# Rescheduling the PSUM copies that ScalarE interleaves with the exponentials of the attention step

A Trainium2 kernel in raw Bass, reviewed for correctness before it was run.

## The reference

~~~python
import numpy as np
import jax
import jax.numpy as jnp
def _softmax(x, axis=-1):
    return jax.nn.softmax(x, axis=axis)
def _gelu(x):
    return jax.nn.gelu(x, approximate=True)
def _silu(x):
    return jax.nn.silu(x)
def _sigmoid(x):
    return jax.nn.sigmoid(x)
def _layernorm(x, axis=-1, eps=1e-05):
    m = jnp.mean(x, axis=axis, keepdims=True)
    v = jnp.var(x, axis=axis, keepdims=True)
    return (x - m) / jnp.sqrt(v + eps)
def _scatter_add(tgt, idx, src, axis=0):
    return tgt.at[idx].add(src)
def _segment_sum(src, seg, n):
    return jax.ops.segment_sum(src, seg, n)
kernel_name = 'mk_macaron_d1_jaxref_r8_83ef56'
def setup_inputs(seed: int=0):
    np.random.seed(seed)
    _w = jnp.asarray
    def _L0_attn_setup():
        import jax, jax.numpy as jnp
        import numpy as np
        LN_EPS = 1e-05
        NUM_HEAD = 16
        key = jax.random.key(seed)
        ks = jax.random.split(key, 10)
        B, S, E = (2, 256, 128)
        sc = 0.02
        return {'x': jax.random.normal(ks[0], (B, S, E), jnp.float32), 'wq': jax.random.normal(ks[1], (E, E), jnp.float32) * sc, 'bq': jax.random.normal(ks[2], (E,), jnp.float32) * sc, 'wk': jax.random.normal(ks[3], (E, E), jnp.float32) * sc, 'bk': jax.random.normal(ks[4], (E,), jnp.float32) * sc, 'wv': jax.random.normal(ks[5], (E, E), jnp.float32) * sc, 'bv': jax.random.normal(ks[6], (E,), jnp.float32) * sc, 'wo': jax.random.normal(ks[7], (E, E), jnp.float32) * sc, 'bo': jax.random.normal(ks[8], (E,), jnp.float32) * sc, 'gamma': jnp.ones((E,), jnp.float32), 'beta': jnp.zeros((E,), jnp.float32)}
    _L0_attn_in = _L0_attn_setup()
    def _L0_ffn_setup():
        import jax, jax.numpy as jnp
        import numpy as np
        B, S, D = (1, 256, 128)
        E, K, F = (64, 8, 96)
        SF = 96
        C = 64
        ROUTED_SCALE = 1.0
        def _moe_forward(x, router_w, w_gate, w_up, w_down, ws_gate_up, ws_down):
            T = x.shape[0]
            logits = x.astype(jnp.float32) @ router_w.T
            probs = jax.nn.softmax(logits, axis=-1)
            topk_w, topk_ids = jax.lax.top_k(probs, K)
            topk_w = topk_w / jnp.sum(topk_w, axis=-1, keepdims=True)
            topk_w = topk_w.astype(x.dtype)
            N = T * K
            flat_e = topk_ids.reshape(-1)
            flat_w = topk_w.reshape(-1)
            tok = jnp.arange(N) // K
            onehot = flat_e[:, None] == jnp.arange(E)[None, :]
            pos = jnp.cumsum(onehot, axis=0)[jnp.arange(N), flat_e] - 1
            valid = pos < C
            idx = jnp.where(valid, flat_e * C + pos, E * C)
            x_buf = jnp.zeros((E * C + 1, x.shape[1]), x.dtype).at[idx].set(x[tok])
            xb = x_buf[:E * C].reshape(E, C, -1)
            g = jnp.einsum('ecd,edf->ecf', xb, w_gate)
            u = jnp.einsum('ecd,edf->ecf', xb, w_up)
            h = jax.nn.silu(g) * u
            y = jnp.einsum('ecf,efd->ecd', h, w_down).reshape(E * C, -1)
            safe = jnp.where(valid, idx, 0)
            contrib = y[safe] * (flat_w * valid.astype(flat_w.dtype))[:, None]
            routed = jax.ops.segment_sum(contrib, tok, num_segments=T)
            routed = routed * ROUTED_SCALE
            gu = x @ ws_gate_up
            sg, su = (gu[:, :SF], gu[:, SF:])
            shared = jax.nn.silu(sg) * su @ ws_down
            return routed + shared
        key = jax.random.key(seed)
        ks = jax.random.split(key, 7)
        w = 0.02
        return {'hidden_states': jax.random.normal(ks[0], (B, S, D), jnp.float32), 'router_w': jax.random.normal(ks[1], (E, D), jnp.float32) * w, 'w_gate': jax.random.normal(ks[2], (E, D, F), jnp.float32) * w, 'w_up': jax.random.normal(ks[3], (E, D, F), jnp.float32) * w, 'w_down': jax.random.normal(ks[4], (E, F, D), jnp.float32) * w, 'ws_gate_up': jax.random.normal(ks[5], (D, 2 * SF), jnp.float32) * w, 'ws_down': jax.random.normal(ks[6], (SF, D), jnp.float32) * w}
    _L0_ffn_in = _L0_ffn_setup()
    _d = {'L0_attn_x': _L0_attn_in['x'], 'L0_attn_wq': _L0_attn_in['wq'], 'L0_attn_bq': _L0_attn_in['bq'], 'L0_attn_wk': _L0_attn_in['wk'], 'L0_attn_bk': _L0_attn_in['bk'], 'L0_attn_wv': _L0_attn_in['wv'], 'L0_attn_bv': _L0_attn_in['bv'], 'L0_attn_wo': _L0_attn_in['wo'], 'L0_attn_bo': _L0_attn_in['bo'], 'L0_attn_gamma': _L0_attn_in['gamma'], 'L0_attn_beta': _L0_attn_in['beta'], 'L0_ffn_router_w': _L0_ffn_in['router_w'], 'L0_ffn_w_gate': _L0_ffn_in['w_gate'], 'L0_ffn_w_up': _L0_ffn_in['w_up'], 'L0_ffn_w_down': _L0_ffn_in['w_down'], 'L0_ffn_ws_gate_up': _L0_ffn_in['ws_gate_up'], 'L0_ffn_ws_down': _L0_ffn_in['ws_down']}
    _x0 = _d['L0_attn_x']
    _d['L0_attn_x'] = jax.random.normal(jax.random.fold_in(jax.random.key(seed), 1), (8, 512, 128), dtype=_x0.dtype)
    del _x0
    return _d
def reference(L0_attn_x, L0_attn_wq, L0_attn_bq, L0_attn_wk, L0_attn_bk, L0_attn_wv, L0_attn_bv, L0_attn_wo, L0_attn_bo, L0_attn_gamma, L0_attn_beta, L0_ffn_router_w, L0_ffn_w_gate, L0_ffn_w_up, L0_ffn_w_down, L0_ffn_ws_gate_up, L0_ffn_ws_down):
    def _L0_attn_ref(x, wq, bq, wk, bk, wv, bv, wo, bo, gamma, beta):
        import jax, jax.numpy as jnp
        import numpy as np
        LN_EPS = 1e-05
        NUM_HEAD = 16
        B, S, E = x.shape
        H = NUM_HEAD
        D = E // H
        Q = x @ wq + bq
        K = x @ wk + bk
        V = x @ wv + bv
        Q = Q.reshape(B * H, S, D)
        K = K.reshape(B * H, S, D)
        V = V.reshape(B * H, S, D)
        scores = jnp.einsum('bqd,bkd->bqk', Q, K) / jnp.sqrt(jnp.float32(D))
        attn = jax.nn.softmax(scores, axis=-1)
        ctx = jnp.einsum('bqk,bkd->bqd', attn, V)
        ctx = ctx.reshape(B, S, E)
        out = ctx @ wo + bo
        out = out + x
        mu = jnp.mean(out, axis=-1, keepdims=True)
        var = jnp.var(out, axis=-1, keepdims=True)
        out = (out - mu) * jax.lax.rsqrt(var + LN_EPS) * gamma + beta
        return out
    def _L0_ffn_ref(hidden_states, router_w, w_gate, w_up, w_down, ws_gate_up, ws_down):
        import jax, jax.numpy as jnp
        import numpy as np
        B, S, D = (1, 256, 128)
        E, K, F = (64, 8, 96)
        SF = 96
        C = 64
        ROUTED_SCALE = 1.0
        def _moe_forward(x, router_w, w_gate, w_up, w_down, ws_gate_up, ws_down):
            T = x.shape[0]
            logits = x.astype(jnp.float32) @ router_w.T
            probs = jax.nn.softmax(logits, axis=-1)
            topk_w, topk_ids = jax.lax.top_k(probs, K)
            topk_w = topk_w / jnp.sum(topk_w, axis=-1, keepdims=True)
            topk_w = topk_w.astype(x.dtype)
            N = T * K
            flat_e = topk_ids.reshape(-1)
            flat_w = topk_w.reshape(-1)
            tok = jnp.arange(N) // K
            onehot = flat_e[:, None] == jnp.arange(E)[None, :]
            pos = jnp.cumsum(onehot, axis=0)[jnp.arange(N), flat_e] - 1
            valid = pos < C
            idx = jnp.where(valid, flat_e * C + pos, E * C)
            x_buf = jnp.zeros((E * C + 1, x.shape[1]), x.dtype).at[idx].set(x[tok])
            xb = x_buf[:E * C].reshape(E, C, -1)
            g = jnp.einsum('ecd,edf->ecf', xb, w_gate)
            u = jnp.einsum('ecd,edf->ecf', xb, w_up)
            h = jax.nn.silu(g) * u
            y = jnp.einsum('ecf,efd->ecd', h, w_down).reshape(E * C, -1)
            safe = jnp.where(valid, idx, 0)
            contrib = y[safe] * (flat_w * valid.astype(flat_w.dtype))[:, None]
            routed = jax.ops.segment_sum(contrib, tok, num_segments=T)
            routed = routed * ROUTED_SCALE
            gu = x @ ws_gate_up
            sg, su = (gu[:, :SF], gu[:, SF:])
            shared = jax.nn.silu(sg) * su @ ws_down
            return routed + shared
        b, s, d = hidden_states.shape
        x = hidden_states.reshape(-1, d)
        out = _moe_forward(x, router_w, w_gate, w_up, w_down, ws_gate_up, ws_down)
        return out.reshape(b, s, d)
    x = L0_attn_x
    x = x + 0.5 * _L0_ffn_ref(_layernorm(x, axis=-1), L0_ffn_router_w, L0_ffn_w_gate, L0_ffn_w_up, L0_ffn_w_down, L0_ffn_ws_gate_up, L0_ffn_ws_down)
    x = x + _L0_attn_ref(_layernorm(x, axis=-1), L0_attn_wq, L0_attn_bq, L0_attn_wk, L0_attn_bk, L0_attn_wv, L0_attn_bv, L0_attn_wo, L0_attn_bo, L0_attn_gamma, L0_attn_beta)
    x = x + 0.5 * _L0_ffn_ref(_layernorm(x, axis=-1), L0_ffn_router_w, L0_ffn_w_gate, L0_ffn_w_up, L0_ffn_w_down, L0_ffn_ws_gate_up, L0_ffn_ws_down)
    return x
_drawn_inputs = setup_inputs
def setup_inputs(seed=0):
    import zlib
    import numpy as np
    out = dict(_drawn_inputs(seed))
    spreads = {'L0_attn_gamma': (1.0, 0.2), 'L0_attn_beta': (0.0, 0.1)}
    factors = {'L0_attn_wq': 8.0,
     'L0_attn_bq': 8.0,
     'L0_attn_wk': 8.0,
     'L0_attn_bk': 8.0,
     'L0_attn_wv': 8.0,
     'L0_attn_bv': 8.0,
     'L0_attn_wo': 8.0,
     'L0_attn_bo': 5.335,
     'L0_ffn_router_w': 8.0,
     'L0_ffn_w_gate': 8.0,
     'L0_ffn_w_up': 8.0,
     'L0_ffn_w_down': 8.0,
     'L0_ffn_ws_gate_up': 8.0,
     'L0_ffn_ws_down': 8.0}
    for name, (base, spread) in spreads.items():
        noise = np.random.default_rng([zlib.crc32(name.encode()), seed]).standard_normal(out[name].shape)
        drawn = base * np.exp(spread * noise) if base else spread * noise
        out[name] = jnp.asarray(drawn.astype(out[name].dtype))
    for name, factor in factors.items():
        out[name] = (out[name] * factor).astype(out[name].dtype)
    return out
~~~

## The kernel before

This version passed the check below.

Parts that the change does not touch are left out, as marked.

~~~python
from contextlib import ExitStack
import concourse.bass as bass
from concourse import mybir
F32 = mybir.dt.float32
BF16 = mybir.dt.bfloat16
U32 = mybir.dt.uint32
ALU = mybir.AluOpType
ACT = mybir.ActivationFunctionType
X = mybir.AxisListType.X
P = 128
def macaron_kernel(nc, x_in, wq, bq, wk, bk, wv, bv, wo, bo, gamma, beta,
                   router_w, w_gate, w_up, w_down, ws_gate_up, ws_down, out):
    B, S, D = x_in.shape
    T = B * S
    NT = T // P
    E, _, F = w_gate.shape
    K8, C = 8, 64
    NP2 = E // 2
    GT = 4
    NG = NT // GT
    NACC = 4
    ACC = T + C
    XW = D + E
    H, HD = 16, 8
    HS = S // H
    NH = P // HS
    NPART = 3
    NR = NPART * NPART * HD
    MR = P - 2
    SCALE = float(HD) ** -0.5
    LN_EPS = 1e-5
    NBUF = 4
    NPB = 8
    AW = 19072
    assert 2 * NACC == NPB and NH * HS == P and C * 2 == P and T % (P * GT) == 0
    x_rows = x_in.rearrange("b s d -> (b s) d")
    out_rows = out.rearrange("b s d -> (b s) d")
    xw_dram = [nc.dram_tensor(f"dispatch_rows{p}", [T, XW], F32, kind="Internal").ap() for p in range(2)]
    parts_dram = nc.dram_tensor("qk_parts", [4, 2 * NPART, P, P], BF16, kind="Internal").ap()
    ctx_dram = nc.dram_tensor("ctx", [4, P, 512], F32, kind="Internal").ap()
    acc_dram = [nc.dram_tensor(f"routed_sums{p}", [NACC * ACC, D], F32, kind="Internal").ap() for p in range(2)]
    with ExitStack() as ctx:
        def sb(name, shape, dt=F32):
            return ctx.enter_context(nc.sbuf_tensor(name, shape, dt))
        def sem(name):
            return ctx.enter_context(nc.semaphore(name))
        def wait(eng, s, value):
            if isinstance(s, Event):
                s, value = s.sem, value + s.base
            if isinstance(value, int) and value <= 0:
                return
            eng.wait_ge(s, value)
# ... lines 53 to 108 left out
        KT = carve(NT * E)
# ... lines 110 to 117 left out
        NGB = 16
# ... lines 119 to 122 left out
        NYB = 4
        y_r = [carve(D) for _ in range(NYB)]
        shh = [carve(GT * P) for _ in range(2)]
        QC = H * P
# ... lines 127 to 162 left out
        psum = ctx.enter_context(nc.psum_tensor("psum", [P, 8 * 512], F32))
# ... lines 164 to 265 left out
        def _(sp):
# ... lines 267 to 336 left out
            def attention():
# ... lines 338 to 356 left out
                def ctx_load(t, r):
                    wait_each(sp, (a_use, use("o", t - 2) + 1 if not isinstance(t, int) or t >= 2 else 0),
                              (a_cst, 16 * t + 16))
                    for k, dst in enumerate((num_r, den2_r)):
# ... lines 361 to 370 left out
                def step(n, r, end=NT):
                    mid = not isinstance(n, int)
                    if mid or n + 3 < end:
                        stack_load(n + 3, (r + 3) % NBUF)
                    if mid or n + 1 < end:
                        max_rows(n + 1, (r + 1) % NBUF)
                    if mid or n >= 1:
                        ctx_store(n - 1, (r - 1) % NBUF)
                    if mid or n + 4 < end:
                        stack_store(n + 4, r)
                    if mid or n >= 1:
                        ctx_load(n - 1, (r - 1) % NBUF)
                for n in range(NBUF):
# ... lines 384 to 396 left out
        def _(pool):
# ... lines 398 to 412 left out
            def ffn(f):
# ... lines 414 to 436 left out
                def shared_add(g, r):
                    wait(pool, f.shh, g + 2 if not isinstance(g, int) or g + 2 < NG else NG)
                    wait(pool, f.shy, g + 1)
                    xs = x_sb[:, bass.ds(g * GT, GT), :]
# ... lines 441 to 460 left out
                LEAD = 12
# ... lines 462 to 498 left out
            def center(t, r):
                xt = x_sb[:, bass.ds(t, 1), :].rearrange("p a d -> p (a d)")
                wait(pool, a_rs, 1 if isinstance(t, int) else 0)
                wait(pool, a_use, use("x", t - 2) + 1 if not isinstance(t, int) or t >= 2 else 0)
                pool.tensor_tensor(xn_r[r % 2], xt, mv[:, bass.ds(t, 1), 0].to_broadcast([P, D]), ALU.subtract)\
                    .then_inc(a_xc, 1)
# ... lines 505 to 510 left out
            def split(t, r):
                p1, p2, p3 = [part_r[r % 2].rearrange("p (qk c t) -> p c qk t", qk=2, c=3)[:, c] for c in range(3)]
                qk, res = [b[r % 2].rearrange("p (qk t) -> p qk t", qk=2) for b in (qk_r, res_r)]
                waits = [(a_read, use("q", t) + 1)]
                if not isinstance(t, int) or t >= 2:
                    waits.append((a_pst, 16 * (t - 1)))
                wait_apart(pool, *waits)
# ... lines 518 to 543 left out
        def _(dve):
# ... lines 545 to 674 left out
                        wait(dve, f.sca[1], 16 * (NP2 // 2))
                    ins = dve.memset(k_st[i][:, :], -1.0)
                ins.then_inc(s_kini, 1)
                dve.wait_ge(s_watt, 16 * 13)
                for i in range(2):
                    dve.tensor_copy(wqk_sb[:, i * D:(i + 1) * D].rearrange("k (d j) -> k d j", d=HD),
                                    wqk_raw[:, i * D:(i + 1) * D].rearrange("k (j d) -> k d j", d=HD)).then_inc(s_wqk, 1)
                for g in range(NG):
                    add(g, g % 2)
                    next_stats(g)
                    if g == 0:
                        variance(0, GT, a_stat, a_aggr, a_ve)
                    if g == 1:
                        inverse_std(0, GT, 1, a_sd, a_rs)
                    if g == 4:
                        dve.wait_ge(s_vini, 2)
                    if g in (4, 5, 6):
                        v_copy(g - 4, g - 4)
            def attention():
                variance(GT, NT, a_stat, a_aggr, a_ve)
                inverse_std(GT, NT, 2, a_sd, a_rs)
                def row_max(t, r, p):
                    dve.wait_ge(a_S, 8 * t + (p + 1))
                    src = psum[:, (p % 2) * 1024:(p % 2) * 1024 + 1024].rearrange("p (a k) -> p a k", a=2)
                    dve.tensor_reduce(mx_r[r % 2][:, 2 * p:2 * p + 2], src, X, ALU.max).then_inc(a_mx, 1)
                def max_high(t, r):
                    dve.wait_ge(a_mx, 8 * t + 8)
                    hl = mhl_r[r % 2].rearrange("p (g h q) -> p g h q", g=NH, h=2)
                    mx = mx_r[r % 2].rearrange("p (g q) -> p g q", g=NH)
                    dve.tensor_copy(hl[:, :, 0, :], mx).then_inc(a_hi, 1)
                def max_low(t, r):
                    dve.wait_ge(a_hi, t + 1)
                    hl = mhl_r[r % 2].rearrange("p (g h q) -> p g h q", g=NH, h=2)
                    mx = mx_r[r % 2].rearrange("p (g q) -> p g q", g=NH)
                    dve.tensor_tensor(hl[:, :, 1, :], mx, hl[:, :, 0, :], ALU.subtract).then_inc(a_hl, 1)
                def ctx_div(t, r):
                    dve.wait_ge(a_cd[r % 2], lap(t, r % 2, 2, 16 * 2))
                    dve.reciprocal(den2_r[r % 2], den2_r[r % 2]).then_inc(a_rc, 1)
                    dve.wait_ge(a_rc, t + 1)
                    wait(dve, a_use, use("o", t - 2) + 1 if not isinstance(t, int) or t >= 2 else 0)
                    dve.tensor_tensor(cT_r[r % 2], num_r[r % 2], den2_r[r % 2], ALU.mult).then_inc(a_ct, 1)
                def z_add(t):
                    dve.wait_ge(a_use, use("o", t) + 1)
                    dve.wait_ge(a_zb, t + 1)
                    z = z_sb[:, bass.ds(t * P, P)]
                    dve.tensor_tensor(z, bank[7][:, 0:P], z, ALU.add).then_inc(a_read, 1)
                def z_stats(t):
                    dve.wait_ge(a_read, use("o", t) + 1)
                    dve.bn_stats(statz[:, bass.ds(t, 1), :].rearrange("p a c -> p (a c)"),
                                 z_sb[:, bass.ds(t * P, P)]).then_inc(a_zs, 1)
                for p in range(8):
                    row_max(0, 0, p)
                max_high(0, 0)
                max_low(0, 0)
                for p in range(8):
                    row_max(1, 1, p)
                max_high(1, 1)
                max_low(1, 1)
                def step(n, r, end=NT):
                    mid = not isinstance(n, int)
                    at = lambda k: (r + k) % NBUF
                    for p in range(8):
                        if mid or n + 2 < end:
                            row_max(n + 2, at(2), p)
                        if p == 2 and (mid or n >= 2):
                            ctx_div(n - 2, at(-2))
                        if p == 4 and (mid or n + 3 < end):
                            v_copy(n + 3, at(3))
                        if p == 5 and (mid or n >= 2):
                            z_add(n - 2)
                    if mid or n + 2 < end:
                        max_high(n + 2, at(2))
                        max_low(n + 2, at(2))
                    if mid or n >= 2:
                        z_stats(n - 2)
                for n in range(NBUF):
                    step(n, n)
                with dve.Fori(1, NT // NBUF - 2) as i:
                    for r in range(NBUF):
                        step(NBUF * i + r, r)
                for n in range(NT - 2 * NBUF, NT):
                    step(n, n % NBUF)
                for t in (NT - 2, NT - 1):
                    ctx_div(t, t % NBUF)
                    z_add(t)
                    z_stats(t)
                for t in range(NT):
                    dve.wait_ge(a_zs, t + 1)
                    dve.bn_aggr(mvz[:, t, :], statz[:, t, :]).then_inc(a_za, 1)
                dve.wait_ge(a_za, NT)
                dve.tensor_scalar(rstdz[:], mvz[:, :, 1], LN_EPS, None, ALU.add).then_inc(a_zve, 1)
                dve.wait_ge(a_zsd, 1)
                dve.reciprocal(rstdz[:], rstdz[:]).then_inc(a_zrs, 1)
                dve.wait_ge(a_zrs, 1)
                dve.scalar_tensor_tensor(out=negm[:], in0=mvz[:, :, 0], scalar=-1.0, in1=rstdz[:],
                                         op0=ALU.mult, op1=ALU.mult).then_inc(a_znm, 1)
                dve.wait_ge(a_xb, NT)
                for g in range(NG):
                    z = z_sb[:, g * GT * P:(g + 1) * GT * P].rearrange("p (i d) -> p i d", i=GT)
                    xs = x_sb[:, g * GT:(g + 1) * GT, :]
                    dve.wait_ge(a_fin1, g + 1)
                    dve.tensor_tensor(xs, xs, z, ALU.add).then_inc(a_fin, 1)
                    dve.wait_ge(a_fin, g + 1)
                    for t in range(g * GT, (g + 1) * GT):
                        dve.bn_stats(stats[:, t, :], x_sb[:, t, :]).then_inc(ffns[1].stat.sem, 1)
            for i in range(NT):
                if i % (NT // 4) == 0:
                    dve.wait_ge(s_x[i // (NT // 4)], 16)
                dve.bn_stats(stats[:, i, :], x_sb[:, i, :]).then_inc(ffns[0].stat.sem, 1)
            dve.wait_ge(s_rwp, 1)
            dve.tensor_copy(rwT[:], bank[0][:, 0:E]).then_inc(s_rws, 1)
            ffn(ffns[0])
            attention()
            ffn(ffns[1])
        @block.scalar
        def _(act):
            def ffn(f):
                wait(act, f.ve, 1)
                act.activation(rstd[:], rstd[:], ACT.Sqrt).then_inc(f.sd.sem, 1)
                def route(g, r):
                    wait(act, f.xtp, g + 1)
                    wait(act, f.lg, g - 1)
                    act.activation(xT_r[r], bank[r][:], ACT.Copy).then_inc(f.xts.sem, 1)
                    act.activation(xT_all[:, bass.ds(g * (GT * P), GT * P)], bank[r][:], ACT.Copy).then_inc(f.xts.sem, 1)
                    wait(act, f.d, GT * (g + 1))
                    wait(act, f.w, g - 1)
                    act.activation(e_r[r], d_r[r], ACT.Exp).then_inc(f.ex.sem, 1)
                route(0, 0)
                route(1, 1)
                with act.Fori(1, NG // 2) as i:
                    for r in range(2):
                        route(2 * i + r, r)
                for b in range(4):
                    wait(act, f.ktp, b + 1)
                    act.activation(KT[:, b * 512:(b + 1) * 512], bank[4 + b][:], ACT.Copy).then_inc(f.kts.sem, 1)
                def shared_up(g, r):
                    wait(act, f.shp, g + 1)
                    wait(act, f.shh, g - 1)
                    act.activation(shs[r][0:F, :], bank[r][0:F, :], ACT.Silu).then_inc(f.shs.sem, 1)
                    act.activation(shu[r][0:F, :], bank[2 + r][0:F, :], ACT.Copy).then_inc(f.shc.sem, 1)
                def shared_out(g, r):
                    wait(act, f.sho, g + 1)
                    wait(act, f.shx, g - 1)
                    act.activation(shy[r], bank[4 + r][:], ACT.Copy, scale=0.5).then_inc(f.shy.sem, 1)
                shared_up(0, 0)
                shared_up(1, 1)
                shared_out(0, 0)
                with act.Fori(1, NG // 2) as i:
                    for r in range(2):
                        shared_up(2 * i + r, r)
                        shared_out(2 * i + (r - 1), 1 - r)
                shared_out(NG - 1, 1)
                for q in range(NP2 // 2):
                    r = q % 2
                    wait(act, f.gtp, q + 1)
                    wait(act, f.gu, q - 1)
                    act.activation(gT[r], bank[r][:, 0:2 * P], ACT.Copy).then_inc(f.gts.sem, 1)
                    wait(act, f.gu, q + 1)
                    wait(act, f.hid, q - 1)
                    act.activation(sil[r][0:F, :], bank[2 + r][0:F, 0:4 * C], ACT.Silu).then_inc(f.sil.sem, 1)
            def attention():
                def std(first, last, count):
                    act.wait_ge(a_ve, count)
                    act.activation(rstd[:, first:last], rstd[:, first:last], ACT.Sqrt).then_inc(a_sd, 1)
                std(0, GT, 1)
                def xT_copy(t, r):
                    act.wait_ge(a_use, use("x", t) + 1)
                    act.activation(xTt_r[r % 2], bank[7][:, 0:P], ACT.Copy).then_inc(a_read, 1)
                def qk_copy(t, r):
                    act.wait_ge(a_use, use("q", t) + 1)
                    wait(act, a_parts, t - 1)
                    for i in range(2):
                        ins = act.activation(qk_r[r % 2][:, i * P:(i + 1) * P].rearrange("p (s g) -> p g s", g=NH),
                                             bank[7][:, i * P:(i + 1) * P].rearrange("p (g s) -> p g s", g=NH),
                                             ACT.Identity, bias=bqk_sb[:, i:i + 1])
                    ins.then_inc(a_read, 1)
                def max_copy(t, r):
                    act.wait_ge(a_use, use("m", t) + 1)
                    if not isinstance(t, int) or t >= 2:
                        act.wait_ge(a_mrow[(r - 2) % NBUF], lap(t - 2, (r - 2) % NBUF, NBUF, 16))
                    act.activation(mT_r[r % 2].rearrange("m (c g) -> m g c", g=NH),
                                   bank[7][0:8, 0:2 * P].bitcast(BF16).rearrange("m (g c) -> m g c", g=NH),
                                   ACT.Copy).then_inc(a_read, 1)
                def ctx_copy(t, r):
                    act.wait_ge(a_PV, 4 * t + 4)
                    if not isinstance(t, int) or t >= 2:
                        act.wait_ge(a_cd[r % 2], lap(t - 2, r % 2, 2, 16 * 2))
                    act.activation(ctx_r[r % 2], bank[6][:, :], ACT.Copy).then_inc(a_cx, 1)
                def step(n, r, end=NT):
                    mid = not isinstance(n, int)
                    for tau in range(16):
                        kt, g = tau // 4, tau % 4
                        act.wait_ge(a_ST, 16 * n + (tau + 1))
                        if g == 0:
                            wait(act, a_PV, 4 * n + (kt - 1))
                        act.activation(p_r[tau % NPB], bank[4 + tau % 2][:, :], ACT.Exp, scale=SCALE).then_inc(a_P, 1)
                        if tau == 1 and (mid or n + 4 < end):
                            xT_copy(n + 4, r)
                        if tau == 3 and (mid or n + 1 < end):
                            max_copy(n + 1, (r + 1) % NBUF)
                        if tau == 5 and (mid or n >= 1):
                            ctx_copy(n - 1, (r - 1) % NBUF)
                        if tau == 7 and (mid or n + 4 < end):
                            qk_copy(n + 4, r)
                for t in range(NBUF):
                    if t == 3:
                        std(GT, NT, 2)
                    xT_copy(t, t)
                    qk_copy(t, t)
                max_copy(0, 0)
                for n in range(NBUF):
                    step(n, n)
                with act.Fori(1, NT // NBUF - 1) as i:
                    for r in range(NBUF):
                        step(NBUF * i + r, r)
                for n in range(NT - NBUF, NT):
                    step(n, n % NBUF)
                ctx_copy(NT - 1, (NT - 1) % NBUF)
                act.wait_ge(a_zve, 1)
                act.activation(rstdz[:], rstdz[:], ACT.Sqrt).then_inc(a_zsd, 1)
                act.wait_ge(a_znm, 1)
                for t in range(NT):
                    z = z_sb[:, t * P:(t + 1) * P]
                    act.activation(z, z, ACT.Identity, scale=rstdz[:, t:t + 1], bias=negm[:, t:t + 1]).then_inc(a_zn, 1)
            ffn(ffns[0])
            attention()
            ffn(ffns[1])
        @block.tensor
        def _(pe):
            def ffn(f):
                def route(g, r):
                    wait(pe, f.xn, g + 1)
                    wait(pe, f.xts, 2 * (g - 1))
                    for j in range(GT):
                        ins = pe.transpose(bank[r][:, j * P:(j + 1) * P], xn_sb[:, r, j, :], ident[:])
                    ins.then_inc(f.xtp.sem, 1)
                    wait(pe, f.xts, 2 * g + 1)
                    wait(pe, f.d, GT * (g - 1))
                    for j in range(GT):
                        ins = pe.matmul(bank[2 + r][:, j * E:(j + 1) * E], xT_r[r][:, j * P:(j + 1) * P], rwT[:],
                                        start=True, stop=True)
                    ins.then_inc(f.lg.sem, 1)
                route(0, 0)
                route(1, 1)
                with pe.Fori(1, NG // 2) as i:
                    for r in range(2):
                        route(2 * i + r, r)
                wait(pe, f.key, NG)
                for u in range(NT // 2):
                    ins = pe.transpose(bank[4 + u // 4][:, (u % 4) * P:(u % 4 + 1) * P], key[:, u * P:(u + 1) * P], ident[:])
                    if u % 4 == 3:
                        ins.then_inc(f.ktp.sem, 1)
                pe.wait_ge(s_wsh, 32)
                def up(g, r):
                    wait(pe, f.shc, g - 1)
                    pe.matmul(bank[r][0:F, :], wsgu_sb[:, 0:F], xT_all[:, bass.ds(g * (GT * P), GT * P)],
                              start=True, stop=True)
                    pe.matmul(bank[2 + r][0:F, :], wsgu_sb[:, F:2 * F], xT_all[:, bass.ds(g * (GT * P), GT * P)],
                              start=True, stop=True).then_inc(f.shp.sem, 1)
                def down(g, r):
                    wait(pe, f.shh, g + 1)
                    wait(pe, f.shy, g - 1)
                    for j in range(GT):
                        ins = pe.matmul(bank[4 + r][:, j * D:(j + 1) * D], shh[r][0:F, j * P:(j + 1) * P], wsd_sb[:],
                                        start=True, stop=True)
                    ins.then_inc(f.sho.sem, 1)
                wait(pe, f.xts, 2 * NG)
                wait(pe, f.kts, 4)
                up(0, 0)
                up(1, 1)
                down(0, 0)
                with pe.Fori(1, NG // 2) as i:
                    up(2 * i, 0)
                    down(2 * i - 1, 1)
                    up(2 * i + 1, 1)
                    down(2 * i, 0)
                down(NG - 1, 1)
                wait(pe, f.rnd, 32)
                pe.transpose(bank[6][0:C, 0:E], slots[0:E, :], ident[0:E, 0:E]).then_inc(f.slp.sem, 1)
                pe.wait_ge(s_wexp, 48)
                def slots_t(q):
                    r = q % 2
                    wait(pe, f.gts, q - 1)
                    for j in range(2):
                        k = 2 * q + j
                        wait(pe, f.gat[k % NGB], 16 * (k // NGB + 1))
                        ins = pe.transpose(bank[r][:, j * P:(j + 1) * P], gat[k % NGB][:, 0:D], ident[:])
                    ins.then_inc(f.gtp.sem, 1)
                def down_e(q):
                    r = q % 2
                    wait(pe, f.hid, q + 1)
                    wait(pe, f.ys, 4 * (q - 1))
                    for j in range(2):
                        for half in range(2):
                            e = 4 * q + 2 * j + half
                            rows = slice(half * C, (half + 1) * C)
                            ins = pe.matmul(bank[4 + r][rows, j * D:(j + 1) * D],
                                            hid[r][0:F, (2 * j + half) * C:(2 * j + half + 1) * C], wd_sb[:, e, :],
                                            start=True, stop=True)
                    ins.then_inc(f.y.sem, 1)
                wait(pe, f.shc, NG)
                wait(pe, f.shy, NG)
                slots_t(0)
                for q in range(NP2 // 2):
                    r = q % 2
                    wait(pe, f.gts, q + 1)
                    wait(pe, f.hid, q - 1)
                    for w, off in ((wg_sb, 0), (wu_sb, 4 * C)):
                        for m in range(4):
                            ins = pe.matmul(bank[2 + r][0:F, off + m * C:off + (m + 1) * C], w[:, 4 * q + m, :],
                                            gT[r][:, m * C:(m + 1) * C], start=True, stop=True)
                    ins.then_inc(f.gu.sem, 1)
                    if q + 1 < NP2 // 2:
                        slots_t(q + 1)
                    if q:
                        down_e(q - 1)
                down_e(NP2 // 2 - 1)
            pe.wait_ge(s_cst, 2)
            pe.wait_ge(s_wr, 16)
            pe.transpose(bank[0][:, 0:E], rw_sb[:], ident[0:E, 0:E]).then_inc(s_rwp, 1)
            pe.wait_ge(s_rws, 1)
            def attention():
                def misc(kind, t):
                    i = use(kind, t)
                    wait(pe, a_read, i)
                def xT(t, r):
                    pe.wait_ge(a_xn, t + 1)
                    misc("x", t)
                    pe.transpose(bank[7][:, 0:P], xn_r[r % 2], ident[:]).then_inc(a_use, 1)
                def qk(t, r):
                    misc("q", t)
                    for i in range(2):
                        ins = pe.matmul(bank[7][:, i * P:(i + 1) * P], wqk_sb[:, i * D:(i + 1) * D], xTt_r[r % 2],
                                        start=True, stop=True)
                    ins.then_inc(a_use, 1)
                def v(t, r):
                    misc("v", t)
                    for g in range(NH):
                        for jj in range(4):
                            ins = pe.matmul(bank[7][jj * 32:(jj + 1) * 32, g * 32:(g + 1) * 32],
                                            xTt_r[r % 2][:, g * HS:(g + 1) * HS],
                                            wv_sb[:].rearrange("e (k jj d) -> e jj k d", k=4, jj=4)[:, jj, :, :],
                                            start=True, stop=True, tile_position=(0, jj * 32))
                    ins.then_inc(a_use, 1)
                def maxT(t, r):
                    pe.wait_ge(a_hl, t + 1)
                    misc("m", t)
                    for g in range(NH):
                        ins = pe.transpose(bank[7][0:8, g * P // 2:(g + 1) * P // 2].bitcast(BF16),
                                           mhl_r[r % 2][:, 8 * g:8 * g + 8], identb[:])
                    ins.then_inc(a_use, 1)
                def proj(t, r):
                    pe.wait_ge(a_ct, t + 1)
                    misc("o", t)
                    pe.matmul(bank[7][:, 0:D], cT_r[r % 2], wo_sb[:], start=True, stop=True).then_inc(a_use, 1)
                def scores(t, r, tau):
                    g, qt = tau // 4, tau % 4
                    if tau == 0:
                        pe.wait_ge(a_stk[r], lap(t, r, NBUF, 16 * (NPART + 1)))
                    if tau % 2 == 0:
                        wait(pe, a_mx, 8 * t + (tau // 2 - 1))
                    rows = slice(0, MR)
                    ins = pe.matmul(bank[tau % 4][:, :], heads(q_st[r], rows, g)[:, qt * P:(qt + 1) * P],
                                    heads(k_st[r], rows, g), start=True, stop=True)
                    if tau % 2:
                        ins.then_inc(a_S, 1)
                def scores_t(t, r, tau):
                    kt, g = tau // 4, tau % 4
                    if tau == 0:
                        pe.wait_ge(a_mrow[r], lap(t, r, NBUF, 16))
                    wait(pe, a_P, 16 * t + (tau - 1))
                    rows = slice(0, P)
                    keys = heads(k_st[r], rows, g)[:, kt * P:(kt + 1) * P]
                    pe.matmul(bank[4 + tau % 2][:, :], keys, heads(q_st[r], rows, g), start=True, stop=True)\
                      .then_inc(a_ST, 1)
                def pv(t, r, kt):
                    pe.wait_ge(a_P, 16 * t + (4 * kt + 4))
                    if kt == 0:
                        wait(pe, a_cx, t)
                        pe.wait_ge(a_read, use("v", t) + 1)
                    for g in range(NH):
                        ins = pe.matmul(bank[6][32 * g:32 * g + 32, :], v_r[r][:, g, kt, :], p_r[(4 * kt + g) % NPB],
                                        start=(kt == 0), stop=(kt == 3), tile_position=(0, 32 * g))
                    ins.then_inc(a_PV, 1)
                def step(n, r, end=NT):
                    mid = not isinstance(n, int)
                    at = lambda k: (r + k) % NBUF
                    for tau in range(16):
                        if tau == 0 and (mid or n + 4 < end):
                            xT(n + 4, r)
                        if tau == 3 and (mid or n + 1 < end):
                            maxT(n + 1, at(1))
                        if tau == 6 and (mid or n + 4 < end):
                            qk(n + 4, r)
                        if tau == 9 and (mid or n + 3 < end):
                            v(n + 3, at(3))
                        if tau == 12 and (mid or n >= 2):
                            proj(n - 2, at(-2))
                        scores_t(n, r, tau)
                        if mid or n + 2 < end:
                            scores(n + 2, at(2), tau)
                        if tau == 3 and (mid or n >= 1):
                            pv(n - 1, at(-1), 3)
                        if tau % 4 == 3 and tau > 3:
                            pv(n, r, tau // 4 - 1)
                pe.wait_ge(s_wqk, 2)
# ... lines 1081 to 1108 left out
_INS = ["L0_attn_x", "L0_attn_wq", "L0_attn_bq", "L0_attn_wk", "L0_attn_bk", "L0_attn_wv", "L0_attn_bv", "L0_attn_wo",
        "L0_attn_bo", "L0_attn_gamma", "L0_attn_beta", "L0_ffn_router_w", "L0_ffn_w_gate", "L0_ffn_w_up",
        "L0_ffn_w_down", "L0_ffn_ws_gate_up", "L0_ffn_ws_down"]
def kernel(**inputs):
# ... lines 1113 to 1117 left out
    for name in _INS:
        a = np.ascontiguousarray(inputs[name])
        arrays[f"in_{name}"] = a
        args.append(nc.dram_tensor(f"in_{name}", a.shape, mybir.dt.from_np(a.dtype), kind="ExternalInput").ap())
    out = nc.dram_tensor("out_x", inputs["L0_attn_x"].shape, F32, kind="ExternalOutput").ap()
# ... lines 1123 to 1126 left out
~~~

## The change

Each ScalarE attention step runs 16 exponentials and slips the small PSUM evacuations for neighbouring tiles between them. The change moves the evacuation of the previous tile's context accumulator later in the step, from tau 5 to tau 9. That spreads the copies over the 16 slots and leaves the last PV group of the previous tile more time to finish, so ScalarE should not stall in front of the copy. Arithmetic, buffers and semaphores stay as they were.

~~~diff
--- before.py
+++ after.py
@@ -871,9 +871,9 @@
                         if tau == 1 and (mid or n + 4 < end):
                             xT_copy(n + 4, r)
                         if tau == 3 and (mid or n + 1 < end):
                             max_copy(n + 1, (r + 1) % NBUF)
-                        if tau == 5 and (mid or n >= 1):
+                        if tau == 9 and (mid or n >= 1):
                             ctx_copy(n - 1, (r - 1) % NBUF)
                         if tau == 7 and (mid or n + 4 < end):
                             qk_copy(n + 4, r)
                 for t in range(NBUF):
~~~

## The check

The check is the build for the chip, then a run in the instruction-level simulator with its race detector on. The run must end, and the outputs must be finite and agree with the reference within bounds. The ways it can end:

A. it passes
B. a data race: two accesses to the same memory (SBUF, PSUM or DRAM) that nothing orders, a PSUM bank conflict among them
C. a semaphore race: a wait that different increments can meet, or an increment or clear that is not ordered with a wait and can change what the wait sees
D. deadlock or hang: instructions wait on each other for ever, whether the build finds the cycle, the simulator stops, or the run times out
E. NaN or inf turns up in an output or on the way
F. wrong values: finite, but they differ from the reference by more than the check allows
G. a read of memory that was never written or still holds another tile's data, or an access out of bounds
H. the build refuses the kernel: no space, an operand or instruction that the hardware rules do not allow, or a check of the builder such as low-precision accumulation
I. the chip stops the program with an error

## The review, before the run

The change alters only ScalarE's program order. `ctx_copy(n - 1)` now follows the exponential of tau 9 instead of tau 5. The question is which waits on other engines depend on that copy, and whether ScalarE needs those engines before it reaches tau 9.

**Bank 6, PE against ScalarE (the riskiest place).** `pv` accumulates four key tiles of one t into `bank[6]`. `ctx_copy` reads the bank after `act.wait_ge(a_PV, 4 * t + 4)`. The bank is reused under `wait(pe, a_cx, t)` in `pv(t, r, 0)`, so PV group 0 of tile n needs `a_cx >= n`. The n-th increment of `a_cx` is the one on `ctx_copy(n - 1)`, and in the code shown no other instruction increments it.

PE order in step n: `pv(n - 1, at(-1), 3)` follows `scores_t` of tau 3. `if tau % 4 == 3 and tau > 3` puts `pv(n, r, 0)` at the end of tau 7. PE issues `scores_t(n, r, 8)` only after that.

ScalarE order in step n: every tau begins with `act.wait_ge(a_ST, 16 * n + (tau + 1))`. At tau 0, 4, 8 and 12 it also does `wait(act, a_PV, 4 * n + (kt - 1))`.

**Step 0.** `wait(pe, a_cx, 0)` is skipped because the helper returns on values at or below zero. No `ctx_copy` is due on ScalarE. PE runs through tau 15, and `a_PV` reaches 3 from groups 0 to 2 of tile 0.

**Step 1.**
- PE tau 0 to 3: `a_ST` goes to 20, then `pv(0, 3)` brings `a_PV` to 4.
- PE tau 4 to 7: `a_ST` goes to 24. Then `pv(1, 0)` has its `a_P >= 20` satisfied, since ScalarE can run tau 0 to 7 and reach `a_P` = 24. It then waits for `a_cx >= 1`.
- ScalarE does `max_copy(2)` at tau 3 and `qk_copy(5)` at tau 7. Both have their PE producers at or before PE tau 6, so neither blocks for good.
- ScalarE tau 8 waits for `a_ST >= 25`. That increment belongs to `scores_t(1, 1, 8)`, which stands behind the blocked `pv(1, 0)` in PE's stream.
- Even without that wait, the next line needs `a_PV >= 4 + (2 - 1) = 5`, and the fifth increment is `pv(1, 0)` itself.
- The only increment that could release PE is on `ctx_copy(0)`, now after ScalarE's tau 9 exponential.

The cycle is closed: PE `pv(1, 0)` waits for `ctx_copy(0)`, which is behind ScalarE tau 8, which waits for PE work at or behind `pv(1, 0)`. With the copy at tau 5 the cycle was open, since `ctx_copy(0)` then needed only `a_PV >= 4` from PE tau 3. The latest workable slot is tau 7.

**Can another engine break it?** SP and VectorE consume the copy's results (`ctx_store`, `ctx_load`, `ctx_div`), and in the code shown neither they nor GpSimd increments `a_cx`, `a_ST` or `a_PV`. They run dry behind it. Step 1 is one of the unrolled steps in `for n in range(NBUF)`, so the stall comes before the `Fori` loop.

**Other points checked.**
- `a_read` order: `ctx_copy` does not increment `a_read`, so the bank 7 chain of `use(...)` counts is unchanged.
- `ctx_r[r % 2]` reuse: guarded by `a_cd` for tile t - 2; unchanged.
- `p_r[tau % NPB]` reuse: guarded by the `a_PV` waits; unchanged.
- Final drain: `ctx_copy(NT - 1)` after the loop is unchanged and is never reached.
- No shape, dtype, address or numeric change. The first FFN and the attention prologue are the same code as before.
- No new unordered access is seen before the stall. The semaphore guards remain and simply cannot be met.

The place that deserves the least trust is the pair `wait(pe, a_cx, t)` in `pv` and the tau 8 waits in ScalarE's `step`.

Chances: A 2%, B 1%, C 1%, D 95%, E 0%, F 0%, G 1%, H 0%, I 0%.

Forecast: D

## The result

The version deadlocked.

~~~text
DeadlockException: Deadlock detected!
simulate(): machine quiescent with 6 timeline(s) still parked — deadlock:
  core 0 I-1285: parked on SemWait { wait: SyncWait { sync_type: semaphore, id: 199, ant_name: Some("a_misc_read"), wait_mode: sem_ge_imm, wait_value: Some(23), wait_reg: None }, receive_overhead_ns: 8 }
  core 0 I-263: parked on SemWait { wait: SyncWait { sync_type: semaphore, id: 221, ant_name: Some("a_ctx_copied"), wait_mode: sem_ge_imm, wait_value: Some(1), wait_reg: None }, receive_overhead_ns: 0 }
  core 0 I-2901: parked on SemWait { wait: SyncWait { sync_type: semaphore, id: 212, ant_name: Some("a_scores_in_psum"), wait_mode: sem_ge_imm, wait_value: Some(29), wait_reg: None }, receive_overhead_ns: 7 }
  core 0 I-2903: parked on DeviceAcquire { device: Engine { engine: DVE, component: WAIT_STAGE }, role: OTHER, parts: DeviceParts { mask: 65535, mode: 0 } }
  core 0 I-4654: parked on SemWait { wait: SyncWait { sync_type: semaphore, id: 218, ant_name: Some("a_scoresT_in_psum"), wait_mode: sem_ge_imm, wait_value: Some(25), wait_reg: None }, receive_overhead_ns: 4 }
  core 0 I-6424: parked on SemWait { wait: SyncWait { sync_type: semaphore, id: 221, ant_name: Some("a_ctx_copied"), wait_mode: sem_ge_imm, wait_value: Some(1), wait_reg: None }, receive_overhead_ns: 12 }
  Core 0: PE waits for ACT, ACT waits for PE.
  The program has branches, so an instruction said to be still to come may never run.
  Core 0: PE is stuck at I-6424 (EventSemaphore, just before kernel.py:1056): a_ctx_copied (Sem221) is 0 and must be >= 1. ACT I-4659 (Activation, kernel.py:862) would add 1, but comes 3 instructions after I-4654, where ACT is stuck; 11 more instructions would add to it.
  Core 0: ACT is stuck at I-4654 (EventSemaphore, just before kernel.py:870): a_scoresT_in_psum (Sem218) is 24 and must be >= 25. PE I-6430 (Matmult, kernel.py:1048) would add 1, but comes 5 instructions after I-6424, where PE is stuck; 167 more instructions would add to it.
  Core 0: PL is stuck at I-1285 (EventSemaphore, just before kernel.py:518): a_misc_read (Sem199) is 19 and must be >= 23. ACT I-4679 (Activation, kernel.py:842) would add 1, but comes 14 instructions after I-4654, where ACT is stuck; 48 more instructions would add to it.
  Core 0: DVE is stuck at I-2901 (TensorReduce, kernel.py:699): a_scores_in_psum (Sem212) is 28 and must be >= 29. PE I-6452 (Matmult, kernel.py:1037) would add 1, but comes 24 instructions after I-6424, where PE is stuck; 67 more instructions would add to it.
[cut]
~~~

## The repair

A later version passed the same check. Against the failing version:

~~~diff
--- before.py
+++ after.py
@@ -734,19 +734,19 @@
                     mid = not isinstance(n, int)
                     at = lambda k: (r + k) % NBUF
                     for p in range(8):
                         if mid or n + 2 < end:
                             row_max(n + 2, at(2), p)
                         if p == 2 and (mid or n >= 2):
                             ctx_div(n - 2, at(-2))
                         if p == 4 and (mid or n + 3 < end):
                             v_copy(n + 3, at(3))
-                        if p == 5 and (mid or n >= 2):
+                        if p == 6 and (mid or n >= 2):
                             z_add(n - 2)
                     if mid or n + 2 < end:
                         max_high(n + 2, at(2))
                         max_low(n + 2, at(2))
                     if mid or n >= 2:
                         z_stats(n - 2)
                 for n in range(NBUF):
                     step(n, n)
                 with dve.Fori(1, NT // NBUF - 2) as i:
@@ -862,23 +862,23 @@
                     act.activation(ctx_r[r % 2], bank[6][:, :], ACT.Copy).then_inc(a_cx, 1)
                 def step(n, r, end=NT):
                     mid = not isinstance(n, int)
                     for tau in range(16):
                         kt, g = tau // 4, tau % 4
                         act.wait_ge(a_ST, 16 * n + (tau + 1))
                         if g == 0:
                             wait(act, a_PV, 4 * n + (kt - 1))
                         act.activation(p_r[tau % NPB], bank[4 + tau % 2][:, :], ACT.Exp, scale=SCALE).then_inc(a_P, 1)
-                        if tau == 1 and (mid or n + 4 < end):
+                        if tau == 0 and (mid or n + 4 < end):
                             xT_copy(n + 4, r)
                         if tau == 3 and (mid or n + 1 < end):
                             max_copy(n + 1, (r + 1) % NBUF)
-                        if tau == 9 and (mid or n >= 1):
+                        if tau == 5 and (mid or n >= 1):
                             ctx_copy(n - 1, (r - 1) % NBUF)
                         if tau == 7 and (mid or n + 4 < end):
                             qk_copy(n + 4, r)
                 for t in range(NBUF):
                     if t == 3:
                         std(GT, NT, 2)
                     xT_copy(t, t)
                     qk_copy(t, t)
                 max_copy(0, 0)
@@ -1060,21 +1060,21 @@
                     mid = not isinstance(n, int)
                     at = lambda k: (r + k) % NBUF
                     for tau in range(16):
                         if tau == 0 and (mid or n + 4 < end):
                             xT(n + 4, r)
                         if tau == 3 and (mid or n + 1 < end):
                             maxT(n + 1, at(1))
                         if tau == 6 and (mid or n + 4 < end):
                             qk(n + 4, r)
-                        if tau == 9 and (mid or n + 3 < end):
+                        if tau == 10 and (mid or n + 3 < end):
                             v(n + 3, at(3))
-                        if tau == 12 and (mid or n >= 2):
+                        if tau == 14 and (mid or n >= 2):
                             proj(n - 2, at(-2))
                         scores_t(n, r, tau)
                         if mid or n + 2 < end:
                             scores(n + 2, at(2), tau)
                         if tau == 3 and (mid or n >= 1):
                             pv(n - 1, at(-1), 3)
                         if tau % 4 == 3 and tau > 3:
                             pv(n, r, tau // 4 - 1)
                 pe.wait_ge(s_wqk, 2)
~~~

## Which parts matter

Each of these was run through the same check:

- only the part of the repair at lines 743 to 743 (from `if p == 5 and (mid or n >= 2):`) of the failing version: deadlocked, as before
- only the part of the repair at lines 871 to 871 (from `if tau == 1 and (mid or n + 4 < end):`) of the failing version: deadlocked, as before
- only the part of the repair at lines 875 to 875 (from `if tau == 9 and (mid or n >= 1):`) of the failing version: passed the check
- only the part of the repair at lines 1069 to 1071 (from `if tau == 9 and (mid or n + 3 < end):`) of the failing version: deadlocked, as before

## Why

The fault is the slot of one copy in ScalarE's stream. The line `if tau == 9 and (mid or n >= 1):` puts `ctx_copy(n - 1, ...)` behind the exponentials of tau 8 and 9. PE needs that copy before it can produce the scores those exponentials wait for.

PE's order in step 1 is as follows.
- `scores_t` for tau 0 to 7 comes first, with `scores(3, ...)` beside it. `pv(0, ..., 3)` stands at tau 3 and brings `a_PV` to 4.
- At the end of tau 7 comes `pv(1, r, 0)`. It holds `wait(pe, a_cx, t)` with t = 1.
- Only then comes `scores_t(1, r, 8)`, which makes the 25th increment of `a_ST` (16 · 1 + 9).

ScalarE's order in step 1 is as follows.
- The exponentials of tau 0 to 7 run on `a_ST` up to 24.
- Tau 8 opens with `act.wait_ge(a_ST, 16 * n + (tau + 1))`, that is `a_ST >= 25`.
- Only after the exponential of tau 9 does `ctx_copy(0)` come, whose `.then_inc(a_cx, 1)` is the first increment of `a_cx`.

So PE stands at `a_cx >= 1`, and the copy that would raise it lies behind ScalarE's tau 8 wait. That wait needs a matmul behind PE's own wait. In step 0 nothing stalled, because `wait(pe, a_cx, 0)` is skipped and no copy is due.

The report gives the same numbers. PE is stuck before line 1056, the `pv` matmul: "a_ctx_copied (Sem221) is 0 and must be >= 1". ACT is stuck before line 870, the exponential: "a_scoresT_in_psum (Sem218) is 24 and must be >= 25".

The tool names I-4659 as the instruction that would raise `a_cx` and says "11 more instructions would add to it". The code has twelve copies: three in the first unrolled steps, four in the `Fori` body, four in the last steps and one at the end. I-4659 is therefore the first, `ctx_copy(0)`.

The VectorE stall follows from the cycle. `row_max(3, 3, 4)` needs `a_S >= 29`. PE has made 24 increments for tiles 0 to 2 and four for tile 3 in tau 0 to 7, which is 28. GpSimd's wait on `a_misc_read` is also short of a ScalarE copy that comes after the stuck point.

The repair line that moves `ctx_copy` back to tau 5 removes the fault, and alone it passed the check. At tau 5 of step 1 `ctx_copy(0)` stands behind the wait `a_ST >= 22` and itself waits for `a_PV >= 4`. PE reaches both counts by its tau 5, before its wait on `a_cx`. PE's wait for `a_cx >= 1` at the end of tau 7 can then be met. This is a cure: the cycle is gone and every guard remains. It also restores the earlier version, which had passed.

The other parts have nothing to do with the fault. Each deadlocked when run alone: `z_add` at p 6, `xT_copy` at tau 0, and `v` at tau 10 together with `proj` at tau 14. None of them changes the order of `pv(1, r, 0)` and `scores_t(1, r, 8)` on PE, or of `ctx_copy(0)` and the tau 8 wait on ScalarE.

By the same reading tau 7 would still be a workable slot, since the copy would stand before the tau 8 wait (not run). The evidence does not settle whether those other parts make the kernel faster, and the report is cut after the VectorE line.

## On a chip

The chip would hang as well: both waits are in the program itself, and each engine works through its own stream, so no timing can open the cycle. This rests on the code and on the Trainium skill's page "Debugging Trainium Hangs", which names an unsatisfiable set of semaphore waits as a cause of kernel hangs; it was not run on a chip.

## The review in hindsight

The review was right, and for the reason the tool reports. The deciding step was to write out both streams of step 1 and find that the 25th `a_ST` increment "stands behind the blocked `pv(1, 0)` in PE's stream", while `ctx_copy(0)` stood behind ScalarE's tau 8 wait. The report shows the same two values, `a_cx` at 0 against 1 and `a_ST` at 24 against 25.

It also found a second wait that would have closed the cycle: the tau 8 line that needs `a_PV >= 5`, whose fifth increment is `pv(1, 0)` itself. It then checked why the tau 5 slot worked, which is what the single-line repair run confirms. Its remark that tau 7 is the latest workable slot follows from the same order but was not run. No real flaw stands out.

## What to carry to other kernels

When a PSUM evacuation moves later in an engine's stream, find the producer's wait for that evacuation and list what the producer issues after it. If the evacuating engine waits for any of that work before it reaches the copy, the two engines deadlock even though no semaphore or count has changed. Do the count on the first step where the wait is real: here step 0 was harmless because the wait value was 0, and step 1 stopped.
